# Graph aggregation with ReLU, weighted residual and row LayerNorm

A Trainium2 kernel in raw Bass, and a series of changes to it. Each change is traced through the code, then its result is given.

The kernel computes 16 groups of four row tiles each. SP streams the adjacency slices of a group into the three slots of `ring`, and TensorE contracts 64 slices with `x_sb`, even slices into partitions 0-63 of `acc` and odd slices into partitions 64-127. ScalarE copies `acc` into `aggT`, and TensorE multiplies it by `wagg2`, which holds `w_agg` twice so that the two halves are summed. VectorE applies the ReLU, the weight, the residual and the normalisation, with ScalarE supplying the square root. Semaphores order all of this: `loaded`, `piece_loaded` and `slot_free` for the ring, `agg_copied` and `rows_done` for the PSUM results, and `dve_step`, `std_ready` and `out_ready` for the row arithmetic.

## The reference

~~~python
import numpy as np
import jax
import jax.numpy as jnp
def _softmax(x, axis=-1):
    return jax.nn.softmax(x, axis=axis)
def _gelu(x):
    return jax.nn.gelu(x, approximate=True)
def _silu(x):
    return jax.nn.silu(x)
def _sigmoid(x):
    return jax.nn.sigmoid(x)
def _layernorm(x, axis=-1, eps=1e-05):
    m = jnp.mean(x, axis=axis, keepdims=True)
    v = jnp.var(x, axis=axis, keepdims=True)
    return (x - m) / jnp.sqrt(v + eps)
def _scatter_add(tgt, idx, src, axis=0):
    return tgt.at[idx].add(src)
def _segment_sum(src, seg, n):
    return jax.ops.segment_sum(src, seg, n)
kernel_name = 'mk_adj_resnorm_d1_adj_r2_59a106'
def setup_inputs(seed: int=0):
    np.random.seed(seed)
    _w = jnp.asarray
    def _rec_inputs():
        import jax
        import jax.numpy as jnp
        _gk = jax.random.key(seed)
        x = -0.000929 + 1 * jax.random.normal(jax.random.fold_in(_gk, 1), (8192, 64), jnp.float32)
        _a = jax.random.bernoulli(jax.random.fold_in(_gk, 2), 0.000488281, (8192, 8192))
        _a = jnp.logical_or(_a, jnp.swapaxes(_a, -1, -2))
        _a = jnp.logical_or(_a, jnp.eye(8192, dtype=bool))
        _af = _a.astype(jnp.float32)
        _af = _af * jax.random.uniform(jax.random.fold_in(_gk, 3), (8192, 8192), jnp.float32, 0.05, 6.10351e-05)
        adj = _af
        return (x, adj)
    x, adj = _rec_inputs()
    def _L0_gnn_setup():
        import jax, jax.numpy as jnp
        import numpy as np
        N, D = (8192, 64)
        key = jax.random.key(seed)
        k1, k2, k3, k4 = jax.random.split(key, 4)
        X = jax.random.normal(k1, (N, D), dtype=jnp.float32)
        A_hat = jax.random.uniform(k2, (N, N), dtype=jnp.float32) / N
        w = jax.random.uniform(k3, (N,), dtype=jnp.float32)
        W_agg = jax.random.normal(k4, (D, D), dtype=jnp.float32) * (1.0 / np.sqrt(D))
        return {'X': X, 'A_hat': A_hat, 'w': w, 'W_agg': W_agg}
    _L0_gnn_all = _L0_gnn_setup()
    _L0_gnn_in = {k: v for k, v in _L0_gnn_all.items() if k in ('w', 'W_agg')}
    del _L0_gnn_all
    return {'x': x, 'adj': adj, 'L0_gnn_w': _L0_gnn_in['w'], 'L0_gnn_W_agg': _L0_gnn_in['W_agg']}
def reference(x, adj, L0_gnn_w, L0_gnn_W_agg):
    import jax
    import jax.numpy as jnp
    def _L0_gnn_ref(X, A_hat, w, W_agg):
        import jax, jax.numpy as jnp
        import numpy as np
        N, D = (8192, 64)
        agg = A_hat @ (X @ W_agg)
        aggregated_term = w[:, None] * jax.nn.relu(agg)
        residual_term = (1.0 - w)[:, None] * X
        return aggregated_term + residual_term
    x = _layernorm(x + _L0_gnn_ref(x, adj, L0_gnn_w, L0_gnn_W_agg), axis=-1)
    return x
_drawn_inputs = setup_inputs
def setup_inputs(seed=0):
    import zlib
    import numpy as np
    out = dict(_drawn_inputs(seed))
    spreads = {}
    factors = {}
    for name, (base, spread) in spreads.items():
        noise = np.random.default_rng([zlib.crc32(name.encode()), seed]).standard_normal(out[name].shape)
        drawn = base * np.exp(spread * noise) if base else spread * noise
        out[name] = jnp.asarray(drawn.astype(out[name].dtype))
    for name, factor in factors.items():
        out[name] = (out[name] * factor).astype(out[name].dtype)
    return out
~~~

## The kernel

This version passes the check below.

~~~python
import concourse.bass as bass
from concourse import mybir
from contextlib import ExitStack
P = 128
D = 64
EPS = 1e-5
HALVES = 1
MAIN_SLOTS = 4
MID_SLOTS = 4
LAST_SLOTS = 4
SUB = 64
LAST_PIECES = ((12, 10), (12, 10), (7, 5, 3, 2, 2, 1))
def gnn_residual_layernorm(nc, x, adj_main, adj_mid, adj_last, w, w_agg, out):
    fp32 = mybir.dt.float32
    ALU = mybir.AluOpType
    ACT = mybir.ActivationFunctionType
    AX = mybir.AxisListType
    T = x.shape[0] // P
    MAIN = adj_main.shape[0]
    G = MAIN + 2
    LAST_T0 = T - LAST_SLOTS
    COLS = MAIN_SLOTS * P
    LOADS = [sum(pieces) for pieces in LAST_PIECES]
    C = len(LOADS)
    SLOT = max(LOADS) * COLS
    assert SUB == T == sum(LOADS) and G * MAIN_SLOTS == T == 64
    assert MID_SLOTS == LAST_SLOTS == MAIN_SLOTS
    DVE_PRE = 2
    DVE_GROUP, VAR_STEP = 7, 6
    ctx = ExitStack()
    with ctx:
        def sb(name, shape):
            return ctx.enter_context(nc.sbuf_tensor(name, shape, fp32))
        def psum(name, shape):
            return ctx.enter_context(nc.psum_tensor(name, shape, fp32))
        def sem(name):
            return ctx.enter_context(nc.semaphore(name))
        ring = sb("ring", [P, C * SLOT])
        x_sb = sb("x_sb", [P, T, D])
        res = sb("res", [P, T, D])
        w_sb = sb("w_sb", [P, T])
        two_minus_w = sb("two_minus_w", [P, T])
        wagg2 = sb("wagg2", [P, D])
        eps = sb("eps", [P, 1])
        ones = sb("ones", [P, sum(len(pieces) - 1 for pieces in LAST_PIECES)])
        aggT = sb("aggT", [P, COLS])
        y = sb("y", [P, MAIN_SLOTS, D])
        sq = sb("sq", [P, MAIN_SLOTS, D])
        rowsum = sb("rowsum", [P, MAIN_SLOTS])
        varsum = sb("varsum", [P, MAIN_SLOTS])
        std = sb("std", [P, MAIN_SLOTS])
        rstd = sb("rstd", [P, MAIN_SLOTS])
        bank = psum("bank", [P, 8, 512])
        acc = bank[:, 0]
        rows_ps = bank[:, 1, 0:MAIN_SLOTS * D]
        loaded = [sem(f"loaded{c}") for c in range(C)]
        piece_loaded = [[sem(f"piece_loaded{c}{k}") for k in range(1, len(pieces))] for c, pieces in enumerate(LAST_PIECES)]
        slot_free = sem("slot_free")
        x_in, w_in, wagg_in = sem("x_in"), sem("w_in"), sem("wagg_in")
        eps_ready = sem("eps_ready")
        agg_copied = sem("agg_copied")
        rows_done = sem("rows_done")
        dve_step = sem("dve_step")
        std_ready = sem("std_ready")
        out_ready = sem("out_ready")
        stored = sem("stored")
        out_rows = out.rearrange("(p t) d -> p t d", p=P)
        block = ctx.enter_context(nc.Block())
        @block.sync
        def _(sp):
            sp.dma_start(x_sb[:], x.rearrange("(p t) d -> p t d", p=P)).then_inc(x_in, 16)
            sp.dma_start(w_sb[:], w.rearrange("(p t) -> p t", p=P)).then_inc(w_in, 16)
            def load(c, group):
                j, n = sum(LOADS[:c]), LOADS[c]
                sp.dma_start(ring[:, c * SLOT:c * SLOT + n * COLS], group[:, :, j:j + n].rearrange("o q s n -> (o q) (s n)")
                             ).then_inc(loaded[c], 16)
            for c in range(C):
                load(c, adj_main[0:1, 0])
            with sp.Fori(1, MAIN) as g:
                for c in range(C):
                    sp.wait_ge(slot_free, g * C + (c + 1 - C))
                    load(c, adj_main[bass.ds(g, 1), 0])
            for c in range(C):
                sp.wait_ge(slot_free, MAIN * C + (c + 1 - C))
                load(c, adj_mid[0:1])
            j = 0
            for c, pieces in enumerate(LAST_PIECES):
                sp.wait_ge(slot_free, (MAIN + 1) * C + (c + 1 - C))
                at = c * SLOT
                for k, n in enumerate(pieces):
                    sp.dma_start(ring[:, at:at + n * COLS], adj_last[:, j:j + n].rearrange("q s n -> q (s n)")
                                 ).then_inc(piece_loaded[c][k - 1] if k else loaded[c], 16)
                    j, at = j + n, at + n * COLS
            sp.wait_ge(out_ready, G - 1)
            sp.dma_start(out_rows[:, 0:LAST_T0], res[:, 0:LAST_T0]).then_inc(stored, 16)
        @block.gpsimd
        def _(pool):
            nc.gpsimd.memset(eps[:], EPS).then_inc(eps_ready, 1)
            for k, piece in enumerate(sum(piece_loaded, [])):
                nc.gpsimd.memset(ones[:, k:k + 1], 1.0).then_inc(piece, 1)
        @block.tensor
        def _(pe):
            def contract(at, j0, n):
                for s in range(n):
                    j = j0 + s
                    last = nc.tensor.matmul(acc[j % 2 * D:(j % 2 + 1) * D], x_sb[:, j],
                                            ring[:, at + s * COLS:at + (s + 1) * COLS], start=j < 2, stop=j >= T - 2)
                return last
            with pe.Fori(0, G) as g:
                pe.wait_ge(x_in, 16)
                pe.wait_ge(wagg_in, 32)
                j = 0
                for c, pieces in enumerate(LAST_PIECES):
                    pe.wait_ge(loaded[c], g * 16 + 16)
                    at = c * SLOT
                    for k, n in enumerate(pieces):
                        if k:
                            pe.wait_ge(piece_loaded[c][k - 1], (g + 1) // G * 16 + 1)
                        last = contract(at, j, n)
                        j, at = j + n, at + n * COLS
                    last.then_inc(slot_free, 1)
                pe.wait_ge(dve_step, g * DVE_GROUP + DVE_PRE)
                for i in range(MAIN_SLOTS):
                    pe.wait_ge(agg_copied, g * MAIN_SLOTS + (i + 1))
                    last = nc.tensor.matmul(rows_ps[:, i * D:(i + 1) * D], aggT[:, i * P:(i + 1) * P], wagg2[:], start=True, stop=True)
                last.then_inc(rows_done, 1)
        @block.scalar
        def _(act):
            for h in range(2):
                act.dma_start(wagg2[h * D:(h + 1) * D, :], w_agg).then_inc(wagg_in, 16)
            nc.scalar.preload_act_table_set("sqrt_and_others")
            act.wait_ge(eps_ready, 1)
            with act.Fori(0, G) as g:
                act.wait_ge(slot_free, g * C + C)
                for i in range(MAIN_SLOTS):
                    nc.scalar.copy(aggT[:, i * P:(i + 1) * P], acc[:, i * P:(i + 1) * P]).then_inc(agg_copied, 1)
                act.wait_ge(dve_step, g * DVE_GROUP + (DVE_PRE + VAR_STEP))
                nc.scalar.activation(std[:], varsum[:], ACT.Sqrt, bias=eps[:, 0:1], scale=1.0 / D).then_inc(std_ready, 1)
                act.wait_ge(out_ready, g + 1)
            act.dma_start(out_rows[:, LAST_T0:T], res[:, LAST_T0:T]).then_inc(stored, 16)
            act.wait_ge(stored, 2 * 16)
        @block.vector
        def _(dve):
            def step(instruction, count):
                instruction.then_inc(dve_step, 1)
                dve.wait_ge(dve_step, count)
            def over_row(v):
                return v.rearrange("p (n o) -> p n o", o=1).to_broadcast([P, v.shape[1], D])
            dve.wait_ge(w_in, 16)
            step(nc.vector.tensor_scalar(two_minus_w[:], w_sb[:], -1.0, 2.0, ALU.mult, ALU.add), 1)
            dve.wait_ge(x_in, 16)
            step(nc.vector.tensor_tensor(res[:], x_sb[:], over_row(two_minus_w[:]), ALU.mult), DVE_PRE)
            with dve.Fori(0, G) as g:
                base = g * DVE_GROUP + DVE_PRE
                residual = res[:, bass.ds(g * MAIN_SLOTS, MAIN_SLOTS)]
                dve.wait_ge(rows_done, g + 1)
                step(nc.vector.scalar_tensor_tensor(out=y[:], in0=rows_ps.rearrange("p (n d) -> p n d", d=D), scalar=0.0,
                                                    in1=over_row(w_sb[:, bass.ds(g * MAIN_SLOTS, MAIN_SLOTS)]),
                                                    op0=ALU.max, op1=ALU.mult), base + 1)
                step(nc.vector.tensor_tensor(y[:], y[:], residual, ALU.add), base + 2)
                step(nc.vector.tensor_reduce(rowsum[:], y[:], AX.X, ALU.add), base + 3)
                step(nc.vector.scalar_tensor_tensor(out=y[:], in0=over_row(rowsum[:]), scalar=-1.0 / D, in1=y[:],
                                                    op0=ALU.mult, op1=ALU.add), base + 4)
                step(nc.vector.tensor_tensor(sq[:], y[:], y[:], ALU.mult), base + 5)
                step(nc.vector.tensor_reduce(varsum[:], sq[:], AX.X, ALU.add), base + VAR_STEP)
                dve.wait_ge(std_ready, g + 1)
                step(nc.vector.reciprocal(rstd[:], std[:]), base + DVE_GROUP)
                nc.vector.tensor_tensor(residual, y[:], over_row(rstd[:]), ALU.mult).then_inc(out_ready, 1)
def kernel(x, adj, L0_gnn_w, L0_gnn_W_agg):
    import numpy as np
    import concourse.bacc as bacc
    from concourse.bass_utils import run_bass_kernel_spmd
    n = x.shape[0]
    t = n // P
    c = t // SUB
    g = (t - MID_SLOTS - LAST_SLOTS) // MAIN_SLOTS
    mid_t0 = g * MAIN_SLOTS
    last_t0 = mid_t0 + MID_SLOTS
    a = np.asarray(adj).reshape(P, t, P, t)
    main = a[:, :mid_t0].reshape(P, g, MAIN_SLOTS // HALVES, HALVES, P, c, SUB).transpose(1, 5, 4, 6, 3, 2, 0)
    mid = a[:, mid_t0:last_t0].reshape(P, MID_SLOTS // HALVES, HALVES, P, c, SUB).transpose(4, 3, 5, 2, 1, 0)
    last = a[:, last_t0:].reshape(P, LAST_SLOTS // HALVES, HALVES, P, t).transpose(3, 4, 2, 1, 0)
    arrays = {
        "x_dram": np.ascontiguousarray(x),
        "adj_main_dram": np.ascontiguousarray(main).reshape(g, c, P, SUB, MAIN_SLOTS * P),
        "adj_mid_dram": np.ascontiguousarray(mid).reshape(c, P, SUB, MID_SLOTS * P),
        "adj_last_dram": np.ascontiguousarray(last).reshape(P, t, LAST_SLOTS * P),
        "w_dram": np.ascontiguousarray(L0_gnn_w),
        "w_agg_dram": np.ascontiguousarray(L0_gnn_W_agg),
    }
    nc = bacc.Bacc("TRN2", target_bir_lowering=False, num_devices=1)
    args = [nc.dram_tensor(name, v.shape, mybir.dt.from_np(v.dtype), kind="ExternalInput").ap() for name, v in arrays.items()]
    out = nc.dram_tensor("out_dram", x.shape, mybir.dt.float32, kind="ExternalOutput").ap()
    gnn_residual_layernorm(nc, *args, out)
    r = run_bass_kernel_spmd(nc, [arrays], core_ids=[0])
    return r.results[0]["out_dram"]
~~~

## The check

Each version is built for the chip and then run in the instruction-level simulator with its race detector on. The run must end, and the outputs must be finite and agree with the reference within bounds. A version can fail by a data race (a PSUM bank conflict among them), a semaphore race, a deadlock, NaN or inf, wrong values, a read of memory that it has not written, or a refusal by the build. The simulator fills memory that was never written with NaN and refuses most reads of bytes that still belong to an earlier tile.

## Change 1, to the kernel above

~~~diff
--- before.py
+++ after.py
@@ -9,7 +9,8 @@
 MID_SLOTS = 4
 LAST_SLOTS = 4
 SUB = 64
-LAST_PIECES = ((12, 10), (12, 10), (7, 5, 3, 2, 2, 1))
+LOADS = (22, 22, 20)
+LAST_PIECES = (8, 4, 4, 2, 1, 1)
 def gnn_residual_layernorm(nc, x, adj_main, adj_mid, adj_last, w, w_agg, out):
     fp32 = mybir.dt.float32
     ALU = mybir.AluOpType
@@ -20,10 +21,10 @@
     G = MAIN + 2
     LAST_T0 = T - LAST_SLOTS
     COLS = MAIN_SLOTS * P
-    LOADS = [sum(pieces) for pieces in LAST_PIECES]
     C = len(LOADS)
     SLOT = max(LOADS) * COLS
-    assert SUB == T == sum(LOADS) and G * MAIN_SLOTS == T == 64
+    ACT_TILES = 2
+    assert SUB == T == sum(LOADS) and sum(LAST_PIECES) == LOADS[-1] and G * MAIN_SLOTS == T == 64
     assert MID_SLOTS == LAST_SLOTS == MAIN_SLOTS
     DVE_PRE = 2
     DVE_GROUP, VAR_STEP = 7, 6
@@ -41,8 +42,7 @@
         w_sb = sb("w_sb", [P, T])
         two_minus_w = sb("two_minus_w", [P, T])
         wagg2 = sb("wagg2", [P, D])
-        eps = sb("eps", [P, 1])
-        ones = sb("ones", [P, sum(len(pieces) - 1 for pieces in LAST_PIECES)])
+        eps, ones = sb("eps", [P, 1]), sb("ones", [P, len(LAST_PIECES) - 1])
         aggT = sb("aggT", [P, COLS])
         y = sb("y", [P, MAIN_SLOTS, D])
         sq = sb("sq", [P, MAIN_SLOTS, D])
@@ -54,7 +54,7 @@
         acc = bank[:, 0]
         rows_ps = bank[:, 1, 0:MAIN_SLOTS * D]
         loaded = [sem(f"loaded{c}") for c in range(C)]
-        piece_loaded = [[sem(f"piece_loaded{c}{k}") for k in range(1, len(pieces))] for c, pieces in enumerate(LAST_PIECES)]
+        piece_loaded = [sem(f"piece_loaded{k}") for k in range(1, len(LAST_PIECES))]
         slot_free = sem("slot_free")
         x_in, w_in, wagg_in = sem("x_in"), sem("w_in"), sem("wagg_in")
         eps_ready = sem("eps_ready")
@@ -83,20 +83,22 @@
             for c in range(C):
                 sp.wait_ge(slot_free, MAIN * C + (c + 1 - C))
                 load(c, adj_mid[0:1])
-            j = 0
-            for c, pieces in enumerate(LAST_PIECES):
+            last = adj_last.rearrange("(o q) s n -> o q s n", o=1)
+            for c in range(C - 1):
                 sp.wait_ge(slot_free, (MAIN + 1) * C + (c + 1 - C))
-                at = c * SLOT
-                for k, n in enumerate(pieces):
-                    sp.dma_start(ring[:, at:at + n * COLS], adj_last[:, j:j + n].rearrange("q s n -> q (s n)")
-                                 ).then_inc(piece_loaded[c][k - 1] if k else loaded[c], 16)
-                    j, at = j + n, at + n * COLS
+                load(c, last)
+            sp.wait_ge(slot_free, (MAIN + 1) * C)
+            j, at = sum(LOADS[:-1]), (C - 1) * SLOT
+            for k, n in enumerate(LAST_PIECES):
+                sp.dma_start(ring[:, at:at + n * COLS], adj_last[:, j:j + n].rearrange("q s n -> q (s n)")
+                             ).then_inc(piece_loaded[k - 1] if k else loaded[C - 1], 16)
+                j, at = j + n, at + n * COLS
             sp.wait_ge(out_ready, G - 1)
             sp.dma_start(out_rows[:, 0:LAST_T0], res[:, 0:LAST_T0]).then_inc(stored, 16)
         @block.gpsimd
         def _(pool):
             nc.gpsimd.memset(eps[:], EPS).then_inc(eps_ready, 1)
-            for k, piece in enumerate(sum(piece_loaded, [])):
+            for k, piece in enumerate(piece_loaded):
                 nc.gpsimd.memset(ones[:, k:k + 1], 1.0).then_inc(piece, 1)
         @block.tensor
         def _(pe):
@@ -109,16 +111,17 @@
             with pe.Fori(0, G) as g:
                 pe.wait_ge(x_in, 16)
                 pe.wait_ge(wagg_in, 32)
-                j = 0
-                for c, pieces in enumerate(LAST_PIECES):
+                for c in range(C - 1):
                     pe.wait_ge(loaded[c], g * 16 + 16)
-                    at = c * SLOT
-                    for k, n in enumerate(pieces):
-                        if k:
-                            pe.wait_ge(piece_loaded[c][k - 1], (g + 1) // G * 16 + 1)
-                        last = contract(at, j, n)
-                        j, at = j + n, at + n * COLS
-                    last.then_inc(slot_free, 1)
+                    contract(c * SLOT, sum(LOADS[:c]), LOADS[c]).then_inc(slot_free, 1)
+                pe.wait_ge(loaded[C - 1], g * 16 + 16)
+                j, at = sum(LOADS[:-1]), (C - 1) * SLOT
+                for k, n in enumerate(LAST_PIECES):
+                    if k:
+                        pe.wait_ge(piece_loaded[k - 1], (g + 1) // G * 16 + 1)
+                    last = contract(at, j, n)
+                    j, at = j + n, at + n * COLS
+                last.then_inc(slot_free, 1)
                 pe.wait_ge(dve_step, g * DVE_GROUP + DVE_PRE)
                 for i in range(MAIN_SLOTS):
                     pe.wait_ge(agg_copied, g * MAIN_SLOTS + (i + 1))
~~~

The change loads the first two chunks of `adj_last` whole, splits only the third by `LAST_PIECES`, makes `piece_loaded` a flat list and adds the constant `ACT_TILES`. Two things are to be checked: whether every wait on `loaded` and `piece_loaded` is met in each group only by the data it guards, and whether the offsets `j` and `at` agree between the loads and `contract`.

Each `loaded[c]` gains 16 per group, from 14 main loads, one of `adj_mid` and one of `adj_last`, and TensorE waits for `g * 16 + 16`. SP reloads slot c only after that chunk's `slot_free` increment (43, 44 and 45 for the last group), which TensorE sends after its own wait on `loaded[c]`. The Trainium skill (TensorE: Matmul & The Clock Gate) has matmuls complete in program order, so the slot has been read, and one load at a time counts on each `loaded[c]`.

Each of the five `piece_loaded` gets 1 from a memset of its own column of `ones` and 16 from one DMA issued after `slot_free` reaches 45. Groups 0 to 14 wait for 1, with their data under `loaded[2]`. Group 15 waits for 17, which needs the whole piece.

Both piece loops start at j = 44 and at = 2 * 11264 = 22528. Pieces begin at j = 44, 52, 56, 60, 62, 63 and end at 64 with at = 32768, inside `C * SLOT` = 33792. Whole loads use the `c * SLOT` and `sum(LOADS[:c])` that `contract` receives.

Verdict: it passes the check.

Result: the version passed the check.

## Change 2, on top of change 1

~~~diff
--- before.py
+++ after.py
@@ -42,7 +42,7 @@
         w_sb = sb("w_sb", [P, T])
         two_minus_w = sb("two_minus_w", [P, T])
         wagg2 = sb("wagg2", [P, D])
-        eps, ones = sb("eps", [P, 1]), sb("ones", [P, len(LAST_PIECES) - 1])
+        eps, one = sb("eps", [P, 1]), sb("one", [P, 1])
         aggT = sb("aggT", [P, COLS])
         y = sb("y", [P, MAIN_SLOTS, D])
         sq = sb("sq", [P, MAIN_SLOTS, D])
@@ -58,7 +58,7 @@
         slot_free = sem("slot_free")
         x_in, w_in, wagg_in = sem("x_in"), sem("w_in"), sem("wagg_in")
         eps_ready = sem("eps_ready")
-        agg_copied = sem("agg_copied")
+        act_copied, dve_copied = sem("act_copied"), sem("dve_copied")
         rows_done = sem("rows_done")
         dve_step = sem("dve_step")
         std_ready = sem("std_ready")
@@ -98,8 +98,8 @@
         @block.gpsimd
         def _(pool):
             nc.gpsimd.memset(eps[:], EPS).then_inc(eps_ready, 1)
-            for k, piece in enumerate(piece_loaded):
-                nc.gpsimd.memset(ones[:, k:k + 1], 1.0).then_inc(piece, 1)
+            for piece in piece_loaded:
+                nc.gpsimd.memset(one[:], 1.0).then_inc(piece, 1)
         @block.tensor
         def _(pe):
             def contract(at, j0, n):
@@ -124,7 +124,10 @@
                 last.then_inc(slot_free, 1)
                 pe.wait_ge(dve_step, g * DVE_GROUP + DVE_PRE)
                 for i in range(MAIN_SLOTS):
-                    pe.wait_ge(agg_copied, g * MAIN_SLOTS + (i + 1))
+                    if i < ACT_TILES:
+                        pe.wait_ge(act_copied, g * ACT_TILES + (i + 1))
+                    else:
+                        pe.wait_ge(dve_copied, g * (MAIN_SLOTS - ACT_TILES) + (i + 1 - ACT_TILES))
                     last = nc.tensor.matmul(rows_ps[:, i * D:(i + 1) * D], aggT[:, i * P:(i + 1) * P], wagg2[:], start=True, stop=True)
                 last.then_inc(rows_done, 1)
         @block.scalar
@@ -135,8 +138,8 @@
             act.wait_ge(eps_ready, 1)
             with act.Fori(0, G) as g:
                 act.wait_ge(slot_free, g * C + C)
-                for i in range(MAIN_SLOTS):
-                    nc.scalar.copy(aggT[:, i * P:(i + 1) * P], acc[:, i * P:(i + 1) * P]).then_inc(agg_copied, 1)
+                for i in range(ACT_TILES):
+                    nc.scalar.copy(aggT[:, i * P:(i + 1) * P], acc[:, i * P:(i + 1) * P]).then_inc(act_copied, 1)
                 act.wait_ge(dve_step, g * DVE_GROUP + (DVE_PRE + VAR_STEP))
                 nc.scalar.activation(std[:], varsum[:], ACT.Sqrt, bias=eps[:, 0:1], scale=1.0 / D).then_inc(std_ready, 1)
                 act.wait_ge(out_ready, g + 1)
@@ -156,6 +159,9 @@
             with dve.Fori(0, G) as g:
                 base = g * DVE_GROUP + DVE_PRE
                 residual = res[:, bass.ds(g * MAIN_SLOTS, MAIN_SLOTS)]
+                dve.wait_ge(slot_free, g * C + C)
+                for i in range(ACT_TILES, MAIN_SLOTS):
+                    nc.vector.tensor_copy(aggT[:, i * P:(i + 1) * P], acc[:, i * P:(i + 1) * P]).then_inc(dve_copied, 1)
                 dve.wait_ge(rows_done, g + 1)
                 step(nc.vector.scalar_tensor_tensor(out=y[:], in0=rows_ps.rearrange("p (n d) -> p n d", d=D), scalar=0.0,
                                                     in1=over_row(w_sb[:, bass.ds(g * MAIN_SLOTS, MAIN_SLOTS)]),
~~~

The change divides the copies of `acc` into `aggT` between ScalarE and VectorE under `act_copied` and `dve_copied`, and replaces the columns of `ones` by a single `one`. Two things are to be checked: whether the repeated memsets of `one[:]` are ordered as the race detector requires, and whether the two engines' reads of the bank holding `acc` may overlap in time.

The Pool block runs the memset of `eps[:]` and then five times `nc.gpsimd.memset(one[:], 1.0).then_inc(piece, 1)`. All five write the same [128, 1] buffer, each increments a different entry of `piece_loaded`, and Pool executes no wait between them. The Trainium skill (GPSIMD Engine Reference) says completion gates whatever waits on the instruction's semaphore and does not hold back the next Pool instruction. The second memset of `one` is therefore not ordered after the first, which is a write-write race. Every one of them stores 1.0, so this breaks only the race detector's rule and would leave the same bytes on a chip.

ScalarE and VectorE both wait for `slot_free` at `g * C + C` and then read `acc`, which is `bank[:, 0]`, on all 128 partitions with no semaphore between them. That is a second fault, a bank conflict. It is met later: in group 0, `slot_free` reaches 3 only after TensorE has waited for all five `piece_loaded` entries, so all five memsets come before either copy.

Verdict: it fails with a data race.

Result: the version failed with a data race.

~~~text
RaceCondition: Single-core race (core 0)
WRITE(one) without proper synchronization with prior op WRITE(one) which is Pool instruction #6, but this WRITE is only synchronized with Pool instructions through #4.
Prior Instruction I-110 :  PL Memset out=[dt.float32@one_set:[[1, 128], [1, 1]]] mode=Const constant=1065353216  update:S[piece_loaded1]++1
Current Instruction I-111 :  PL Memset out=[dt.float32@one_set:[[1, 128], [1, 1]]] mode=Const constant=1065353216  update:S[piece_loaded2]++1
~~~

## Change 3, on top of change 1

~~~diff
--- before.py
+++ after.py
@@ -58,7 +58,7 @@
         slot_free = sem("slot_free")
         x_in, w_in, wagg_in = sem("x_in"), sem("w_in"), sem("wagg_in")
         eps_ready = sem("eps_ready")
-        agg_copied = sem("agg_copied")
+        act_copied, dve_copied = sem("act_copied"), sem("dve_copied")
         rows_done = sem("rows_done")
         dve_step = sem("dve_step")
         std_ready = sem("std_ready")
@@ -124,7 +124,10 @@
                 last.then_inc(slot_free, 1)
                 pe.wait_ge(dve_step, g * DVE_GROUP + DVE_PRE)
                 for i in range(MAIN_SLOTS):
-                    pe.wait_ge(agg_copied, g * MAIN_SLOTS + (i + 1))
+                    if i < ACT_TILES:
+                        pe.wait_ge(act_copied, g * ACT_TILES + (i + 1))
+                    else:
+                        pe.wait_ge(dve_copied, g * (MAIN_SLOTS - ACT_TILES) + (i + 1 - ACT_TILES))
                     last = nc.tensor.matmul(rows_ps[:, i * D:(i + 1) * D], aggT[:, i * P:(i + 1) * P], wagg2[:], start=True, stop=True)
                 last.then_inc(rows_done, 1)
         @block.scalar
@@ -135,8 +138,8 @@
             act.wait_ge(eps_ready, 1)
             with act.Fori(0, G) as g:
                 act.wait_ge(slot_free, g * C + C)
-                for i in range(MAIN_SLOTS):
-                    nc.scalar.copy(aggT[:, i * P:(i + 1) * P], acc[:, i * P:(i + 1) * P]).then_inc(agg_copied, 1)
+                for i in range(ACT_TILES):
+                    nc.scalar.copy(aggT[:, i * P:(i + 1) * P], acc[:, i * P:(i + 1) * P]).then_inc(act_copied, 1)
                 act.wait_ge(dve_step, g * DVE_GROUP + (DVE_PRE + VAR_STEP))
                 nc.scalar.activation(std[:], varsum[:], ACT.Sqrt, bias=eps[:, 0:1], scale=1.0 / D).then_inc(std_ready, 1)
                 act.wait_ge(out_ready, g + 1)
@@ -156,6 +159,9 @@
             with dve.Fori(0, G) as g:
                 base = g * DVE_GROUP + DVE_PRE
                 residual = res[:, bass.ds(g * MAIN_SLOTS, MAIN_SLOTS)]
+                dve.wait_ge(slot_free, g * C + C)
+                for i in range(ACT_TILES, MAIN_SLOTS):
+                    nc.vector.tensor_copy(aggT[:, i * P:(i + 1) * P], acc[:, i * P:(i + 1) * P]).then_inc(dve_copied, 1)
                 dve.wait_ge(rows_done, g + 1)
                 step(nc.vector.scalar_tensor_tensor(out=y[:], in0=rows_ps.rearrange("p (n d) -> p n d", d=D), scalar=0.0,
                                                     in1=over_row(w_sb[:, bass.ds(g * MAIN_SLOTS, MAIN_SLOTS)]),
~~~

The change gives the first `ACT_TILES` copies of `acc` into `aggT` to ScalarE and the rest to VectorE, with semaphores `act_copied` and `dve_copied`. Two things are to be checked: whether the two engines' reads of the bank holding `acc` may overlap in time, and whether the waits on `act_copied` and `dve_copied` cover every tile of `aggT` in each group.

In group 0 ScalarE waits for `slot_free` at 3 and copies columns 0-255 of `acc`; VectorE waits for the same `slot_free` at 3 and copies columns 256-511. `acc` is `bank[:, 0]`, one 2 KiB bank, and both engines read it on partitions 0-127. ScalarE has otherwise waited only on `eps_ready`, and VectorE on `w_in`, `x_in` and its own `dve_step`. One TensorE increment releases both, and neither engine's copies wait for the other's.

The Trainium skill (PSUM — Partial Sum Buffer) says that two engines may not access one bank within the same 32-partition quadrant at once, reads against reads and disjoint columns included. The reads share all four quadrants with no order between them, so they conflict; on a chip an overlap raises `PSUM_COLLISION` and can corrupt the data read.

The counts do hold. Each group adds 2 to `act_copied` and 2 to `dve_copied`, and TensorE waits for `2g + 1` and `2g + 2` on each, covering all four tiles of `aggT`. The kernel fails on the bank.

Verdict: it fails with a data race.

Result: the version failed with a data race.

~~~text
PsumBankConflict: PSUM bank conflict (core 0): Activation READ(bank) and the earlier DVE READ(bank) both use PSUM bank 0, partitions 0-31, and nothing orders them: the earlier instruction is DVE instruction #4 and engine Activation is only synchronized with DVE instructions through #0. Two engines may not access one 2048-byte PSUM bank within the same 32-partition quadrant at the same time, reads included and whether or not their bytes overlap (here partitions 0-127 on DVE and 0-127 on Activation): the bank is one single-ported RAM per partition and the hardware does not arbitrate. On trn2 the NEFF runs to completion and NRT reports TRAINIUM_NC_ERROR_TYPE_PSUM_COLLISION (NRT_EXEC_COMPLETED_WITH_ERR, code 1004), a colliding read can return corrupted data and a colliding Activation or DVE write is mostly dropped; measured for every pairing of a PE write, an Activation read or write and a DVE read or write in one block, clean across quadrants and across banks. Order the two with a semaphore wait, or put them on different banks. (neuron-cc's scheduler fences such pairs, in a pass concourse does not run; Tile serializes the accesses to each PSUM bank.)
[cut]
~~~
